# A change to a kernel

A Trainium2 kernel in Tile for eight cores. Each change is traced through the code before it is run; then its result is given, and at the end why.

## The inputs

From the reference program:

~~~python
kernel_name = 'mk_conv_seq_d1_conv_nchw128_a1e073'
_drawn_inputs = setup_float32
def setup_float32(seed: int = 0):
    np.random.seed(seed)
    _w = jnp.asarray
    def _rec_inputs():
        import jax
        import jax.numpy as jnp
        _gk = jax.random.key(0)
        x = -0.000125 + 0.9999 * jax.random.normal(jax.random.fold_in(_gk, 1), (4, 128, 128, 512), jnp.float32)
        return x
    x = _rec_inputs()
    def _L0_conv_setup():
        import jax, jax.numpy as jnp
        import numpy as np
        EPS = 1e-06
        KH, KW = (3, 3)
        def _rmsnorm2d(x, g):
            ms = jnp.mean(jnp.square(x), axis=1, keepdims=True)
            return x * jax.lax.rsqrt(ms + EPS) * g[None, :, None, None]
        key = jax.random.key(0)
        ks = jax.random.split(key, 5)
        B, C, F, T = (4, 128, 128, 512)
        H = 2 * C
        x = jax.random.normal(ks[0], (B, C, F, T), dtype=jnp.float32)
        g_norm = jnp.ones((C,), dtype=jnp.float32)
        w_in = jax.random.normal(ks[1], (2 * H, C), dtype=jnp.float32) * 0.05
        b_in = jnp.zeros((2 * H,), dtype=jnp.float32)
        w_dw = jax.random.normal(ks[2], (H, 1, KH, KW), dtype=jnp.float32) * 0.1
        b_dw = jnp.zeros((H,), dtype=jnp.float32)
        w_out = jax.random.normal(ks[3], (C, H), dtype=jnp.float32) * 0.05
        b_out = jnp.zeros((C,), dtype=jnp.float32)
        return {'x': x, 'g_norm': g_norm, 'w_in': w_in, 'b_in': b_in, 'w_dw': w_dw, 'b_dw': b_dw, 'w_out': w_out, 'b_out': b_out}
    _L0_conv_all = _L0_conv_setup()
    _L0_conv_in = {k: v for k, v in _L0_conv_all.items() if k in ('g_norm', 'w_in', 'b_in', 'w_dw', 'b_dw', 'w_out', 'b_out', )}
    del _L0_conv_all
    return {
        "x": x,
        "L0_conv_g_norm": _L0_conv_in["g_norm"],
        "L0_conv_w_in": _L0_conv_in["w_in"],
        "L0_conv_b_in": _L0_conv_in["b_in"],
        "L0_conv_w_dw": _L0_conv_in["w_dw"],
        "L0_conv_b_dw": _L0_conv_in["b_dw"],
        "L0_conv_w_out": _L0_conv_in["w_out"],
        "L0_conv_b_out": _L0_conv_in["b_out"],
    }
def setup_float32(seed=0):
    import zlib
    import numpy as np
    out = dict(_drawn_inputs(seed))
    spreads = {'L0_conv_g_norm': (1.0, 0.6),
     'L0_conv_b_in': (0.0, 0.8),
     'L0_conv_b_dw': (0.0, 0.1),
     'L0_conv_b_out': (0.0, 0.1)}
    factors = {}
    for name, (base, spread) in spreads.items():
        noise = np.random.default_rng([zlib.crc32(name.encode()), seed]).standard_normal(out[name].shape)
        drawn = base * np.exp(spread * noise) if base else spread * noise
        out[name] = jnp.asarray(drawn.astype(out[name].dtype))
    for name, factor in factors.items():
        out[name] = (out[name] * factor).astype(out[name].dtype)
    return out
def setup_inputs():
    return {k: jnp.asarray(v).astype(jnp.bfloat16) for k, v in setup_float32(0).items()}
~~~

## The kernel

This version passes the check below.

~~~python
import numpy as np
import concourse.bass as bass
from concourse import mybir
from concourse.libnrt import (
    PhysicalAddress,
    get_dma_mask_from_physical,
    logical_to_physical_core_id,
)
BF = mybir.dt.bfloat16
F32 = mybir.dt.float32
ACT = mybir.ActivationFunctionType
ALU = mybir.AluOpType
POOL = mybir.EngineType.Pool
C = 128
T = 512
TP = T + 2
ROWS = 64
G = 4
NCH = ROWS // G
EPS = 1e-6
GROUPS = [list(range(8))]
LAND = 6
ARMS = 512
SEQ = """
square:2 c2:-1 a0:0 b1:0 moments:2 flip:1
c3:-1 spread:1 a1:0 b2:0
c0:0 project:-1 a2:0 b3:0
c1:0 a3:0 b0:1
"""
def input_shard_spec():
    return {"x": (("core_a", "core_b"), None, None, None)}
def _masks_table():
    t = np.zeros((2, 128, 2), np.float32)
    par = (np.arange(128) // 32) % 2
    t[:] = 1.0
    t[0, par == 0, 0] = 0.0
    t[1, par == 1, 1] = 0.0
    return t
def _constant_loads(nc, const, work, ins):
    K, R = {}, {}
    def raw(name, shape, dtype=BF):
        R[name] = work.tile(shape, dtype, name=name)
        return R[name]
    sel = np.zeros((128, 32), np.float32)
    sel[np.arange(128), np.arange(128) % 32] = 1.0
    tables = np.concatenate([np.eye(128, dtype=np.float32), sel[:, 0:4], 0.5 * sel], axis=1)
    nc.scalar.dma_start(raw("tables", [128, 164], F32)[:], nc.inline_tensor(tables, name="tables_d")[:, :])
    nc.scalar.dma_start(
        raw("win_raw", [128, 4, 128])[:], ins["L0_conv_w_in"][:, :].rearrange("(k p) c -> p k c", p=128)
    )
    nc.scalar.dma_start(raw("g16", [128, 1])[:], ins["L0_conv_g_norm"][:].rearrange("(p o) -> p o", o=1))
    raw("bin16", [128, 2, 4])
    bin_v = ins["L0_conv_b_in"][:].rearrange("(s m i c) -> i c s m", s=2, m=4, i=2)
    raw("dw16", [128, 4, 9])
    dw_v = ins["L0_conv_w_dw"][:, :, :, :].rearrange("(m i c) o h w -> i c m (o h w)", m=4, i=2)
    for i in range(2):
        for par in range(2):
            p0 = 64 * i + 32 * par
            for half in range(2):
                nc.gpsimd.dma_start(R["bin16"][p0 : p0 + 32, half, :], bin_v[i, :, half, :])
    for i in range(2):
        for par in range(2):
            p0 = 64 * i + 32 * par
            nc.scalar.dma_start(R["dw16"][p0 : p0 + 32, :, :], dw_v[i])
    nc.scalar.dma_start(raw("wout_raw", [128, 256])[:], ins["L0_conv_w_out"][:, :])
    raw("bdw16", [128, 8])
    for q in range(4):
        nc.gpsimd.dma_start(R["bdw16"][32 * q : 32 * q + 32, :], ins["L0_conv_b_dw"][:].rearrange("(g p) -> p g", p=32))
    nc.gpsimd.dma_start(raw("bo16", [128, 1])[:], ins["L0_conv_b_out"][:].rearrange("(p o) -> p o", o=1))
    return K, R
def _norm_constants(nc, const, work, K):
    K["ones"] = const.tile([128, 1], BF, name="ones")
    nc.vector.memset(K["ones"][:], 1.0 / 128.0)
    K["mhalf"] = const.tile([128, 16], F32, name="mhalf")
    nc.vector.memset(K["mhalf"][:], -0.5)
    warm = work.tile([128, 1], F32, name="warm")
    nc.scalar.activation(warm[:], K["mhalf"][:, 0:1], ACT.Silu)
def _gate_constants(nc, const, work, psum, K, R):
    K["eye"] = const.tile([128, 128], BF, name="eye")
    nc.vector.tensor_copy(K["eye"][:], R["tables"][:, 0:128])
    K["pick"] = const.tile([128, 4, 128], BF, name="pick")
    nc.vector.tensor_copy(K["pick"][:], R["tables"][:, 128:132].unsqueeze(2).to_broadcast([128, 4, 128]))
    g = work.tile([128, 1], F32, name="g")
    nc.vector.tensor_copy(g[:], R["g16"][:])
    K["win"] = const.tile([128, 512], BF, name="win")
    for k in range(4):
        tp = psum.tile([128, 128], BF, name="tp", tag="b")
        nc.tensor.transpose(tp[:], R["win_raw"][:, k, :], K["eye"][:])
        nc.vector.tensor_scalar(K["win"][:, 128 * k : 128 * k + 128], tp[:], g[:, 0:1], None, ALU.mult)
    K["b_in"] = const.tile([128, 2, 4], F32, name="b_in")
    nc.vector.tensor_copy(K["b_in"][:, 0, :], R["bin16"][:, 0, :])
    nc.vector.tensor_scalar(K["b_in"][:, 1, :], R["bin16"][:, 1, :], 0.5, None, ALU.mult)
def _conv_constants(nc, const, work, K, R):
    wsel = work.tile([128, 4, 2, 3, 2], BF, name="wsel")
    nc.vector.memset(wsel[:], 0.0)
    for i in range(2):
        for par in range(2):
            p0 = 64 * i + 32 * par
            for ab in range(2):
                for q in range(2):
                    kf = 2 * ab + par - q
                    if 0 <= kf <= 2:
                        nc.vector.tensor_copy(
                            wsel[p0 : p0 + 32, :, ab, :, q], R["dw16"][p0 : p0 + 32, :, 3 * kf : 3 * kf + 3]
                        )
    K["taps"] = const.tile([128, 4, 2, 3, 64], BF, name="taps")
    nc.vector.tensor_tensor(
        K["taps"][:].rearrange("p m a t (q c) -> p (m a t q) c", q=2),
        R["tables"][:, 132:164].unsqueeze(1).to_broadcast([128, 48, 32]),
        wsel[:].rearrange("p m a t q -> p (m a t q)").unsqueeze(2).to_broadcast([128, 48, 32]),
        ALU.mult,
    )
    K["b_dw"] = const.tile([128, 8], F32, name="b_dw")
    nc.vector.tensor_copy(K["b_dw"][:], R["bdw16"][:])
def _project_constants(nc, const, work, psum, K, R):
    wrep = work.tile([128, 8, 4, 32], BF, name="wrep")
    for q in range(4):
        nc.vector.tensor_copy(wrep[:, :, q, :], R["wout_raw"][:].rearrange("p (g c) -> p g c", g=8))
    K["wout"] = const.tile([128, 8, 128], BF, name="wout")
    for k in range(8):
        tp = psum.tile([128, 128], BF, name="tp", tag="b")
        nc.tensor.transpose(tp[:], wrep[:, k, :, :].rearrange("p q c -> p (q c)"), K["eye"][:])
        nc.scalar.copy(K["wout"][:, k, :], tp[:])
    K["b_out"] = const.tile([128, 1], F32, name="b_out")
    nc.vector.tensor_copy(K["b_out"][:], R["bo16"][:])
def kernel(tc, ins, outs):
    nc = tc.nc
    x, out = ins["x"], outs[0]
    out_v = out[:, :, :, :].rearrange("b c (h f) t -> c b h (f t)", h=2)
    pid_sp = nc.sync.partition_id()
    half = nc.sync.snap(pid_sp % 2)
    masks_d = nc.inline_tensor(_masks_table(), name="mask_table")
    xv = x[:, :, :, :].rearrange("b c f t -> (b c) f t")
    with (
        tc.sbuf_pool(name="const", bufs=1) as const,
        tc.sbuf_pool(name="setup", bufs=1) as work,
        tc.sbuf_pool(name="land", bufs=1) as landp,
        tc.sbuf_pool(name="xin", bufs=6) as xin,
        tc.sbuf_pool(name="sqp", bufs=1) as sqp,
        tc.sbuf_pool(name="xnp", bufs=2) as xnp,
        tc.sbuf_pool(name="sig", bufs=2) as sig,
        tc.sbuf_pool(name="thp", bufs=3) as thp,
        tc.sbuf_pool(name="yp", bufs=3) as ypool,
        tc.sbuf_pool(name="zp", bufs=7) as zpool,
        tc.sbuf_pool(name="ob", bufs=4) as obp,
        tc.psum_pool(name="ps", bufs=4) as psum,
    ):
        duo = lambda name: psum.tile([128, 2, T], F32, name=name, tag="b")
        K, R = _constant_loads(nc, const, work, ins)
        masks = const.tile([128, 2], F32, name="masks")
        r4s = [const.tile([128, 4, 32], BF, name=f"r4_{s}") for s in range(2)]
        for t in r4s:
            nc.gpsimd.memset(t[:], 0.0)
        land = [landp.tile([128, 7, 2 * T], BF, name=f"land{s}") for s in range(LAND)]
        _norm_constants(nc, const, work, K)
        xs, sqs, ts, xns, ys, zs, ths = {}, {}, {}, {}, {}, {}, {}
        last = NCH - 1
        h0 = lambda k: 1 if k < 0 else 0
        def load(k):
            xg = xs[k] = xin.tile([128, G, T], BF, name="xg")
            if k < 0:
                nc.sync.dma_start(xg[:, 2:3, :], xv[:, bass.ds(half * 63, 1), :])
                nc.sync.dma_start(xg[:, 3:4, :], xv[:, bass.ds(half * 64, 1), :])
            elif k < NCH - 1:
                nc.sync.dma_start(xg[:], xv[:, bass.ds(half * 64 + 4 * k + 1, 4), :])
            else:
                nc.sync.dma_start(xg[:, 0:3, :], xv[:, bass.ds(half * 64 + 4 * k + 1, 3), :])
                nc.sync.dma_start(xg[:, 3:4, :], xv[:, bass.ds(half * 63 + 64, 1), :])
        def square(k):
            sq = sqs[k] = sqp.tile([128, G, T], BF, name="sq")
            r0 = 2 * h0(k)
            nc.vector.tensor_tensor(sq[:, r0:, :], xs[k][:, r0:, :], xs[k][:, r0:, :], ALU.mult)
        def flip(k):
            rt = duo("rt")[:, 0, 0:128]
            nc.tensor.matmul(rt, r4s[k % 2][:].rearrange("p r q -> p (r q)"), K["eye"][:], start=True, stop=True)
            t = ts[k] = sig.tile([128, 128], BF, name="rts")
            nc.scalar.copy(t[:], rt)
        def moments(k):
            ms = duo("ms")[:, 0, 0 : 4 * G]
            sq = sqs.pop(k)
            r0 = 2 * h0(k)
            for r in range(r0, 4):
                for q in range(4):
                    j = 4 * r + q
                    nc.tensor.matmul(ms[:, j : j + 1], sq[:, r, 128 * q : 128 * q + 128], K["ones"][:], start=True, stop=True)
            mse = sig.tile([128, 4 * G], F32, name="mse")
            nc.vector.tensor_scalar(mse[:, 4 * r0 :], ms[:, 4 * r0 :], EPS, None, ALU.add)
            nc.gpsimd.tensor_tensor(
                r4s[k % 2][:, r0:, 0:4], mse[:, 4 * r0 :].rearrange("p (r q) -> p r q", q=4),
                K["mhalf"][:, 4 * r0 :].rearrange("p (r q) -> p r q", q=4), ALU.pow,
            )
        def spread(k):
            t = ts.pop(k)
            hs = range(h0(k), 2)
            ps = {h: duo("ps") for h in hs}
            for q in range(4):
                for h in hs:
                    for j in range(2):
                        r = 2 * h + j
                        nc.tensor.matmul(
                            ps[h][:, j, 128 * q : 128 * q + 128], K["pick"][32 * r : 32 * r + 32, q, :],
                            t[32 * r : 32 * r + 32, :], start=True, stop=True, tile_position=(32 * r, 0),
                        )
            xn = xns[k] = xnp.tile([128, G, T], BF, name="xn")
            for h in hs:
                nc.vector.tensor_tensor(xn[:, 2 * h : 2 * h + 2, :], xs[k][:, 2 * h : 2 * h + 2, :], ps[h][:], ALU.mult)
        def gate_matmuls(p, k, m, s):
            xn = xns[k]
            for pair in range(h0(k), 2):
                for i in range(2):
                    for par in range(2):
                        o = 64 * i + 32 * par
                        c0 = 256 * s + 64 * m + 32 * i
                        nc.tensor.matmul(
                            p[o : o + 32, pair, :], K["win"][:, c0 : c0 + 32], xn[:, 2 * pair + par, :],
                            start=True, stop=True, tile_position=(0, o),
                        )
        def gate_b(k, m):
            if m == 0:
                ys[k] = ypool.tile([128, 4, 2, TP], BF, name="y")
                nc.gpsimd.memset(ys[k][:, :, :, 0:2], 0.0)
            p0 = h0(k)
            p = duo("pb")
            gate_matmuls(p, k, m, 1)
            th = ths[k, m] = thp.tile([128, 2, T], F32, name="th")
            nc.scalar.activation(th[:, p0:, :], p[:, p0:, :], ACT.Tanh, bias=K["b_in"][:, 1, m : m + 1], scale=0.5)
            nc.vector.tensor_scalar(th[:, p0:, :], th[:, p0:, :], 1.0, None, ALU.add)
        def gate_a(k, m):
            y, p0 = ys[k], h0(k)
            p = duo("pa")
            gate_matmuls(p, k, m, 0)
            th = ths.pop((k, m))
            nc.vector.scalar_tensor_tensor(
                y[:, m, p0:, 2:TP], p[:, p0:, :], K["b_in"][:, 0, m : m + 1], th[:, p0:, :], ALU.add, ALU.mult
            )
            edge = 0 if k < 0 else 1 if k == last else None
            if edge is not None:
                nc.vector.tensor_scalar(y[:, m, 1, 2:TP], y[:, m, 1, 2:TP], masks[:, edge : edge + 1], None, ALU.mult)
        def conv(k, m):
            yp, yc = ys[k - 1], ys[k]
            cs = duo("cs")
            for ab in range(2):
                for kt in range(3):
                    for j in range(2):
                        src = yp[:, m, 1] if j + ab == 0 else yc[:, m, j + ab - 1]
                        for i in range(2):
                            nc.tensor.matmul(
                                cs[64 * j : 64 * j + 64, i, :], K["taps"][64 * i : 64 * i + 64, m, ab, kt, :],
                                src[64 * i : 64 * i + 64, kt : kt + T],
                                start=(ab == 0 and kt == 0), stop=(ab == 1 and kt == 2), tile_position=(64 * i, 64 * j),
                            )
            z = zs[k, m] = zpool.tile([128, 2, T], BF, name="z")
            for i in range(2):
                g = 2 * m + i
                nc.scalar.activation(z[:, i, :], cs[:, i, :], ACT.Silu, bias=K["b_dw"][:, g : g + 1])
        def project(k):
            os_ = [duo(f"o{h}") for h in range(2)]
            for g in range(8):
                z = zs[k, g // 2]
                for r in range(4):
                    nc.tensor.matmul(
                        os_[r // 2][:, r % 2, :], K["wout"][32 * r : 32 * r + 32, g, :], z[32 * r : 32 * r + 32, g % 2, :],
                        start=(g == 0), stop=(g == 7), tile_position=(32 * r, 0),
                    )
            obs = [obp.tile([128, 2, T], BF, name="ob") for h in range(2)]
            shifted = lambda r: xs[k - 1][:, 3, :] if r == 0 else xs[k][:, r - 1, :]
            for h in range(2):
                ob = obs[h]
                if k >= last - 1:
                    for j in range(2):
                        nc.vector.scalar_tensor_tensor(
                            ob[:, j, :], os_[h][:, j, :], K["b_out"][:, 0:1], shifted(2 * h + j), ALU.add, ALU.add
                        )
                    continue
                nc.scalar.activation(ob[:], os_[h][:], ACT.Identity, bias=K["b_out"][:, 0:1])
                if h == 0:
                    for j in range(2):
                        nc.gpsimd.tensor_tensor(ob[:, j, :], ob[:, j, :], shifted(j), ALU.add)
                else:
                    nc.gpsimd.tensor_tensor(ob[:], ob[:], xs[k][:, 1:3, :], ALU.add)
            if k < last:
                return [(4 * k + 2 * h, obs[h][:]) for h in range(2)]
            return [(4 * k + r, obs[r // 2][:, r % 2 : r % 2 + 1, :]) for r in range(4)]
        pieces = [0]
        def exchange(k, parts):
            bufs = []
            for _, ob in parts:
                bufs.append(land[pieces[0] % LAND][:, :, 0 : ob.shape[1] * T])
                pieces[0] += 1
            with tc.collective(
                replica_groups=GROUPS, shared_outs=bufs, sems=len(parts), stream=("s", k % 2), alternate_barrier_sems=True
            ) as cc:
                for arm in tc.SwitchCoreId([POOL], n=ARMS):
                    rank = arm.logical % 8
                    base = arm.logical - rank
                    phys = [logical_to_physical_core_id(base + r, arm.node_id_4, trn_type="TRN2") for r in range(8)]
                    if rank:
                        dst = PhysicalAddress.from_phys(phys[0], node_id=arm.node_id_4)
                        for (_, ob), buf, sem in zip(parts, bufs, cc.sems):
                            cc.remote_dma(
                                buf[:, rank - 1, :], ob.rearrange("p r t -> p (r t)"),
                                remote_sem=sem, pid=dst.pnc, routing_id=dst.rid,
                                dma_engine_mask=get_dma_mask_from_physical(phys[rank], phys[0]),
                            )
                    else:
                        total = sum(bin(get_dma_mask_from_physical(phys[r], phys[0])).count("1") for r in range(1, 8))
                        cc.wait_entry_barrier(synchronizes=bufs)
                        for buf, sem in zip(bufs, cc.sems):
                            cc.wait_inc(sem, total, acquire=[buf])
            with tc.If(pid_sp == 0):
                for f, ob in parts:
                    nc.sync.dma_start(out_v[:, 0, 0, f * T : (f + ob.shape[1]) * T], ob.rearrange("p r t -> p (r t)"))
                for (f, ob), buf in zip(parts, bufs):
                    f0, f1 = f * T, (f + ob.shape[1]) * T
                    nc.sync.dma_start(out_v[:, 0, 1, f0:f1], buf[:, 0, :])
                    for b in range(1, 4):
                        nc.sync.dma_start(out_v[:, b, :, f0:f1], buf[:, 2 * b - 1 : 2 * b + 1, :])
        for k in range(-1, 1):
            load(k)
        nc.sync.dma_start(
            masks[:], masks_d[:, :, :].rearrange("h p m -> (h p) m")[bass.ds(half * 128, 128), :]
        )
        load(1)
        with tc.manual_schedule(engines={mybir.EngineType.PE, mybir.EngineType.Activation, mybir.EngineType.DVE}):
            for j in range(-3, NCH + 1):
                if 2 <= j + 3 <= last:
                    load(j + 3)
                for op in SEQ.split():
                    name, ch = op.split(":")
                    k = j + int(ch)
                    if not (0 if name[0] == "c" or name == "project" else -1) <= k <= last:
                        continue
                    if name == "square":
                        square(k)
                    elif name == "moments":
                        moments(k)
                        if k == -1:
                            _gate_constants(nc, const, work, psum, K, R)
                    elif name == "flip":
                        flip(k)
                    elif name == "spread":
                        spread(k)
                    elif name[0] == "b":
                        gate_b(k, int(name[1]))
                    elif name[0] == "a":
                        gate_a(k, int(name[1]))
                        if k == -1 and name == "a1":
                            _conv_constants(nc, const, work, K, R)
                        if k == 0 and name == "a1":
                            _project_constants(nc, const, work, psum, K, R)
                    elif name[0] == "c":
                        conv(k, int(name[1]))
                    elif name == "project":
                        exchange(k, project(k))
~~~

## The check

Each version is built for the chip and then run in the instruction-level simulator with its race detector on. The run must end, and the outputs must be finite and agree with the reference within bounds. A version can fail by a data race, a semaphore race, a deadlock, NaN or inf, wrong values, a read of memory that it has not written, or a refusal by the build. The simulator fills memory that was never written with NaN and refuses most reads of bytes that still belong to an earlier tile. Tile gives a tile its slot at its first write; tiles of one tag take their slots in the order in which the code first writes them, while other ready work may be reordered; a deadlock over slots is found when the kernel is built.

## Change 1, to the kernel above

~~~diff
--- before.py
+++ after.py
@@ -22,9 +22,9 @@
 LAND = 6
 ARMS = 512
 SEQ = """
-square:2 c2:-1 a0:0 b1:0 moments:2 flip:1
-c3:-1 spread:1 a1:0 b2:0
-c0:0 project:-1 a2:0 b3:0
+c2:-1 a0:0 b1:0 flip:1
+c3:-1 sp0:1 a1:0 b2:0 moments:2
+c0:0 sp1:1 project:-1 a2:0 b3:0 square:3
 c1:0 a3:0 b0:1
 """
 def input_shard_spec():
@@ -53,20 +53,20 @@
     bin_v = ins["L0_conv_b_in"][:].rearrange("(s m i c) -> i c s m", s=2, m=4, i=2)
     raw("dw16", [128, 4, 9])
     dw_v = ins["L0_conv_w_dw"][:, :, :, :].rearrange("(m i c) o h w -> i c m (o h w)", m=4, i=2)
-    for i in range(2):
-        for par in range(2):
-            p0 = 64 * i + 32 * par
-            for half in range(2):
-                nc.gpsimd.dma_start(R["bin16"][p0 : p0 + 32, half, :], bin_v[i, :, half, :])
-    for i in range(2):
-        for par in range(2):
-            p0 = 64 * i + 32 * par
-            nc.scalar.dma_start(R["dw16"][p0 : p0 + 32, :, :], dw_v[i])
-    nc.scalar.dma_start(raw("wout_raw", [128, 256])[:], ins["L0_conv_w_out"][:, :])
+    blocks = [(i, 64 * i + 32 * par) for i in range(2) for par in range(2)]
+    for i, p0 in blocks:
+        nc.scalar.dma_start(R["bin16"][p0 : p0 + 32, :, :].rearrange("p s m -> p (s m)"), bin_v[i])
+    raw("wout_raw", [128, 256])
     raw("bdw16", [128, 8])
-    for q in range(4):
-        nc.gpsimd.dma_start(R["bdw16"][32 * q : 32 * q + 32, :], ins["L0_conv_b_dw"][:].rearrange("(g p) -> p g", p=32))
-    nc.gpsimd.dma_start(raw("bo16", [128, 1])[:], ins["L0_conv_b_out"][:].rearrange("(p o) -> p o", o=1))
+    raw("bo16", [128, 1])
+    def late():
+        for i, p0 in blocks:
+            nc.sync.dma_start(R["dw16"][p0 : p0 + 32, :, :], dw_v[i])
+        for q in range(4):
+            nc.sync.dma_start(R["bdw16"][32 * q : 32 * q + 32, :], ins["L0_conv_b_dw"][:].rearrange("(g p) -> p g", p=32))
+        nc.sync.dma_start(R["wout_raw"][:], ins["L0_conv_w_out"][:, :])
+        nc.sync.dma_start(R["bo16"][:], ins["L0_conv_b_out"][:].rearrange("(p o) -> p o", o=1))
+    R["late"] = late
     return K, R
 def _norm_constants(nc, const, work, K):
     K["ones"] = const.tile([128, 1], BF, name="ones")
@@ -189,21 +189,21 @@
                 r4s[k % 2][:, r0:, 0:4], mse[:, 4 * r0 :].rearrange("p (r q) -> p r q", q=4),
                 K["mhalf"][:, 4 * r0 :].rearrange("p (r q) -> p r q", q=4), ALU.pow,
             )
-        def spread(k):
-            t = ts.pop(k)
-            hs = range(h0(k), 2)
-            ps = {h: duo("ps") for h in hs}
+        def spread(k, h):
+            if h < h0(k):
+                return
+            t = ts[k]
+            ps = duo("ps")
             for q in range(4):
-                for h in hs:
-                    for j in range(2):
-                        r = 2 * h + j
-                        nc.tensor.matmul(
-                            ps[h][:, j, 128 * q : 128 * q + 128], K["pick"][32 * r : 32 * r + 32, q, :],
-                            t[32 * r : 32 * r + 32, :], start=True, stop=True, tile_position=(32 * r, 0),
-                        )
-            xn = xns[k] = xnp.tile([128, G, T], BF, name="xn")
-            for h in hs:
-                nc.vector.tensor_tensor(xn[:, 2 * h : 2 * h + 2, :], xs[k][:, 2 * h : 2 * h + 2, :], ps[h][:], ALU.mult)
+                for j in range(2):
+                    r = 2 * h + j
+                    nc.tensor.matmul(
+                        ps[:, j, 128 * q : 128 * q + 128], K["pick"][32 * r : 32 * r + 32, q, :],
+                        t[32 * r : 32 * r + 32, :], start=True, stop=True, tile_position=(32 * r, 0),
+                    )
+            if k not in xns:
+                xns[k] = xnp.tile([128, G, T], BF, name="xn") if k >= 0 else work.tile([128, G, T], BF, name="xn_halo")
+            nc.vector.tensor_tensor(xns[k][:, 2 * h : 2 * h + 2, :], xs[k][:, 2 * h : 2 * h + 2, :], ps[:], ALU.mult)
         def gate_matmuls(p, k, m, s):
             xn = xns[k]
             for pair in range(h0(k), 2):
@@ -312,43 +312,53 @@
                     nc.sync.dma_start(out_v[:, 0, 0, f * T : (f + ob.shape[1]) * T], ob.rearrange("p r t -> p (r t)"))
                 for (f, ob), buf in zip(parts, bufs):
                     f0, f1 = f * T, (f + ob.shape[1]) * T
-                    nc.sync.dma_start(out_v[:, 0, 1, f0:f1], buf[:, 0, :])
-                    for b in range(1, 4):
-                        nc.sync.dma_start(out_v[:, b, :, f0:f1], buf[:, 2 * b - 1 : 2 * b + 1, :])
+                    nc.sync.dma_start(out_v[:, 1:4, 0, f0:f1], buf[:, 1:7:2, :])
+                    nc.sync.dma_start(out_v[:, :, 1, f0:f1], buf[:, 0:7:2, :])
         for k in range(-1, 1):
             load(k)
         nc.sync.dma_start(
             masks[:], masks_d[:, :, :].rearrange("h p m -> (h p) m")[bass.ds(half * 128, 128), :]
         )
+        R["late"]()
         load(1)
+        load(2)
+        def run(name, k):
+            if not (0 if name[0] == "c" or name == "project" else -1) <= k <= last:
+                return
+            if name == "square":
+                square(k)
+            elif name == "moments":
+                moments(k)
+            elif name == "flip":
+                flip(k)
+            elif name[0:2] == "sp":
+                spread(k, int(name[2]))
+            elif name[0] == "b":
+                gate_b(k, int(name[1]))
+            elif name[0] == "a":
+                gate_a(k, int(name[1]))
+            elif name[0] == "c":
+                conv(k, int(name[1]))
+            elif name == "project":
+                exchange(k, project(k))
+        def run_all(ops, j):
+            for op in ops.split():
+                name, ch = op.split(":")
+                k = j + int(ch)
+                if j == 0 and name in ("b1", "b2", "b3"):
+                    m = name[1]
+                    run("b" + m, -1)
+                    run("a" + m, -1)
+                run(name, k)
         with tc.manual_schedule(engines={mybir.EngineType.PE, mybir.EngineType.Activation, mybir.EngineType.DVE}):
-            for j in range(-3, NCH + 1):
-                if 2 <= j + 3 <= last:
+            run_all("square:-1 moments:-1 square:0 moments:0", 0)
+            _gate_constants(nc, const, work, psum, K, R)
+            run_all("square:1 flip:-1 sp1:-1 b0:-1 a0:-1 flip:0 sp0:0 sp1:0 moments:1 b0:0", 0)
+            _conv_constants(nc, const, work, K, R)
+            run_all("square:2", 0)
+            for j in range(NCH + 1):
+                if 3 <= j + 3 <= last:
                     load(j + 3)
-                for op in SEQ.split():
-                    name, ch = op.split(":")
-                    k = j + int(ch)
-                    if not (0 if name[0] == "c" or name == "project" else -1) <= k <= last:
-                        continue
-                    if name == "square":
-                        square(k)
-                    elif name == "moments":
-                        moments(k)
-                        if k == -1:
-                            _gate_constants(nc, const, work, psum, K, R)
-                    elif name == "flip":
-                        flip(k)
-                    elif name == "spread":
-                        spread(k)
-                    elif name[0] == "b":
-                        gate_b(k, int(name[1]))
-                    elif name[0] == "a":
-                        gate_a(k, int(name[1]))
-                        if k == -1 and name == "a1":
-                            _conv_constants(nc, const, work, K, R)
-                        if k == 0 and name == "a1":
-                            _project_constants(nc, const, work, psum, K, R)
-                    elif name[0] == "c":
-                        conv(k, int(name[1]))
-                    elif name == "project":
-                        exchange(k, project(k))
+                run_all(SEQ, j)
+                if j == 0:
+                    _project_constants(nc, const, work, psum, K, R)
~~~

### Trace

1. Hunks in diff order.
 - `SEQ`: `spread` becomes `sp0`/`sp1`; `moments:2` moves to row 2; `square:3` replaces `square:2`. Tags `sq`, `rts`, `xn`, PSUM `b`.
 - `_constant_loads`: `bin16` by four scalar DMAs; `dw16`, `bdw16`, `wout_raw`, `bo16` deferred to `late()` on sync.
 - `spread(k, h)`: one PSUM tile per half; chunk -1 uses `work` tile `xn_halo`.
 - `exchange`: four output DMAs per piece become two, with stepped slices of `buf`.
 - Driver: `late()`, `load(2)` up front, explicit prologue, chunk -1's gates folded into j=0, and `_project_constants` after j=0.

2. `bin16`. `bin_v` is `"(s m i c) -> i c s m"` with 512 = 2·4·2·32, so `bin_v[i]` is [32, 2, 4]. The destination `rearrange("p s m -> p (s m)")` is [32, 8]. Both hold 256 elements in the order c, s, m. Source steps are c:1, s:256, m:64, and 256 = 4·64, so s and m form one run of 8 at step 64. The element pairing is right: column 4s+m gets b_in[256s+64m+32i+c], which the old per-half DMA also gave. Does the builder demand equal ranks? The Trainium skill does not say, and no printed line tests it. This stays an open risk rather than a finding. The four blocks start at 0, 32, 64 and 96, so all partitions are written. The elements are 2 bytes and neither cast nor transposed, so the skill's DMA page, which ties casts and accumulates to GpSimd, raises no objection to the scalar queue.

3. `late()`. Are those bytes written under the same names before the first read? `raw("wout_raw", ...)`, `raw("bdw16", ...)` and `raw("bo16", ...)` only create the tiles. `R["late"]()` runs before `load(1)`, outside and ahead of the manual schedule. The readers are `_conv_constants` (`dw16`, `bdw16`) and `_project_constants` (`wout_raw`, `bo16`), both later in the code. `dw16` is covered by the four `blocks`, and `bdw16` by `32 * q` for q = 0..3. No bytes are missing, and Tile makes the DMA-to-DVE dependencies. Closed by the call's position.

4. Prologue in order: square -1, moments -1, square 0, moments 0, gate constants, square 1, flip -1, sp1 -1, b0 -1, a0 -1, flip 0, sp0 0, sp1 0, moments 1, b0 0, conv constants, square 2.
 - `sq` has one slot. Each square follows the previous chunk's moments: square 1 after moments 0, square 2 after moments 1.
 - `r4s[1]` is written by moments -1, read by flip -1, then rewritten by moments 1. `r4s[0]` is written by moments 0 and read by flip 0. For k=-1 only rows 2:4 are written; rows 0:2 hold the `memset(t[:], 0.0)`, so flip -1 reads no NaN.
 - `eye`, `pick`, `win` and `b_in` come from `_gate_constants`, before flip -1.

5. j=0 body, expanded: a0(0); b1(-1), a1(-1), b1(0); flip 1; sp0(1); a1(0); b2(-1), a2(-1), b2(0); moments 2; c0(0); sp1(1); a2(0); b3(-1), a3(-1), b3(0); square 3; c1(0); a3(0); b0(1). `c2:-1`, `c3:-1` and `project:-1` give k=-1 and fall to the bound 0. Does the `j == 0` test fire in the prologue calls? They name only `b0`, so it does not.
 - c0(0) needs `ys[-1]` and `ys[0]` at m=0: a0(-1) and a0(0) precede it. c1(0) needs a1(-1) and a1(0): both done. At j=1, c2(0) and c3(0) need m=2,3 of both, finished in j=0.
 - `ys[-1]` has only pair 1 written, and conv(0) reads `yp[:, m, 1]` only. Columns 0:2 are memset in `gate_b` at m=0.
 - `th`, three slots: each b(-1) is followed by its a(-1), so at most two are live.

6. Steady state, j=5: c2(4), a0(5), b1(5), flip 6, c3(4), sp0(6), a1, b2, moments 7, c0(5), sp1(6), project 4, a2, b3, square 8, c1(5), a3, b0(6).
 - moments 7 uses sq 7 from j=4; square 8 follows it, so the single slot turns over in order.
 - flip 6 reads `r4s[0]`, written by moments 6 at j=4; moments 7 writes `r4s[1]`, last read by flip 5 at j=4.
 - xn 6 takes the slot of xn 4, whose last reader a3(4) was at j=4. b0(6) follows both halves.
 - y 6 takes the slot of y 3. Its last readers are c2(4) and c3(4), which come before b0(6) here.
 - `ts[k]` is no longer popped, yet its last reader sp1(6) precedes flip 7, and the slot belongs to flip 8.
 - z: z(5,0) plus four z(4,·) are live at project 4, five of seven.

7. Input slots, `xin` bufs=6. Loads -1..2 come first, then load 3 at j=0. load(5) at j=2 reuses xs[-1]'s slot, last read as `shifted(0)` in project(0) at j=1. In general load(j+3) needs xs[j-3], last read by project(j-2) at j-1. The last load is 15 at j=12; square 15 is at the end of j=12. j=16 runs c2(15), c3(15), project 15. No slot wait closes a cycle.

8. Spread and PSUM. Tag `b` has four slots of two banks. `ps[:, j]` with r=2h+j sends row tile 32r to bank j, one row tile per bank, so the skill's PSUM rule against two row tiles in one bank is kept. Nothing accumulates: every matmul is `start=True, stop=True` on its own 128 columns. For k=-1, `sp1` alone writes rows 2:4 of `xn_halo`, and `gate_matmuls` reads pairs from `h0(k)=1`, rows 2 and 3. Its name is unique in `work`, so no rotation touches it. Each PSUM tile is drained by ACT or DVE in the same program order, with project's two the most that the written order needs at once; likely no slot deadlock results.

9. Space: `xn_halo` adds 4096 B. `land` 86016, `xin` 24576, `sqp` 4096, `xnp` 8192, `sig` 640, `thp` 12288, `yp` 24672, `zp` 14336, `ob` 8192 give 183008. Constants near 8.4K and setup near 4.6K bring about 196K, then about 200K bytes with the halo. The limit of about 208 KiB is over 5 KiB away.

10. Output DMAs. Rank 2b+h lands in `buf[:, rank-1]`. h=1 gives 0, 2, 4, 6 = `0:7:2`, paired with `out_v[:, :, 1]` b=0..3. h=0, b=1..3 gives 1, 3, 5 = `1:7:2`, paired with `out_v[:, 1:4, 0]`. Shapes are [128,4,F] and [128,3,F]. (b=0, h=0) still comes from `ob`. All eight shares are written once, inside the land row. The collective's waits `cc.wait_inc(sem, total, acquire=[buf])` are untouched, and land rotation still counts two pieces per chunk, four at the last.

11. GpSimd still receives the pow before the flip that needs it: moments(k+2) in one trip, flip in the next. Exchange k is opened on every core alike, ahead of that core's own waits in its arm, so likely no peer waits for work behind its own wait.

12. Weighing: ordering, slots, indices and coverage close. The riskiest new access is the rotated halo path through `xn_halo` and the folded a/b(-1), closed by `if j == 0 and name in ("b1", "b2", "b3")` ahead of c1(0). What remains is the unequal rank of the `bin16` DMA, which could only end as a build refusal; no printed line shows one. The forecast is a pass.

Verdict before the run: it passes the check (chance of passing: 72 in 100).

### Result

The version passed the check.

## Why change 1 passed

A near version deadlocked:

~~~text
concourse.bass_interp.DeadlockException: Deadlock detected!
Tile y_2007 (needed by I-2008, InstMemset from kernel.py::221) is waiting for a slot of tag 'y' (without tag= or offset=, a tile's tag is its name) of pool 'yp' (bufs=3); all of that tag's slots are held by y_261, y_323, y_583.
Tile xg_2021 (needed by I-2022, InstDMACopy from kernel.py::165) is waiting for a slot of tag 'xg' (without tag= or offset=, a tile's tag is its name) of pool 'xin' (bufs=6); all of that tag's slots are held by xg_164, xg_167, xg_180, xg_182, xg_357, xg_629.
[cut]
~~~

From that version to this one:

~~~diff
--- before.py
+++ after.py
@@ -203,5 +203,5 @@
                     )
             if k not in xns:
-                xns[k] = xnp.tile([128, G, T], BF, name="xn")
+                xns[k] = xnp.tile([128, G, T], BF, name="xn") if k >= 0 else work.tile([128, G, T], BF, name="xn_halo")
             nc.vector.tensor_tensor(xns[k][:, 2 * h : 2 * h + 2, :], xs[k][:, 2 * h : 2 * h + 2, :], ps[:], ALU.mult)
         def gate_matmuls(p, k, m, s):
@@ -313,6 +313,6 @@
                 for (f, ob), buf in zip(parts, bufs):
                     f0, f1 = f * T, (f + ob.shape[1]) * T
-                    nc.sync.dma_start(out_v[:, 0, 1, f0:f1], buf[:, 0, :])
-                    nc.sync.dma_start(out_v[:, 1:4, :, f0:f1], buf[:, 1:7, :].rearrange("p (b h) n -> p b h n", h=2))
+                    nc.sync.dma_start(out_v[:, 1:4, 0, f0:f1], buf[:, 1:7:2, :])
+                    nc.sync.dma_start(out_v[:, :, 1, f0:f1], buf[:, 0:7:2, :])
         for k in range(-1, 1):
             load(k)
~~~

The place most likely to break is the slot of chunk -1's normalised tile. In trip j=0 the order is a1(-1), `sp0:1`, b2(-1), a2(-1), b3(-1), a3(-1). Tag `xn` of `xnp` has two slots. With chunk -1 in that tag, xn(-1) and xn(0) fill them, so the DVE multiply of sp0(1), the first write of xn(1), needs xn(-1)'s slot. That slot is free only after the PE matmuls of a3(-1), which come later.

Those matmuls cannot arrive. The PSUM tiles of sp0(1), a1(0), a2(-1) and moments(2) are each drained by the blocked multiply or by DVE work ordered behind it, and they take all four `b` slots. `work.tile([128, G, T], BF, name="xn_halo")` breaks the cycle: xn(1) takes a free slot.

The near version deadlocked without that line; its other differing hunk only regroups output DMAs, which write no tile and so wait for no slot. Its printed waits are probably downstream: likely y(2) behind y(-1), y(0), y(1), and the load of chunk 5 behind six held `xg` tiles. The `xn` wait itself is likely among the cut lines. The first kernel kept chunk -1 in `xnp` safely, because a3(-1) was issued in trip j=-1 and `spread:1` for chunk 1 only in j=0. The deciding rule is the check's: a slot is given at first write, and a slot cycle is found at build.

On a chip. No chip run of this version is shown, and a pass in the simulator leaves that open.

The trace in hindsight. Step 8 decided it, with "so no rotation touches it", but never traced what xn(1) would have waited for. Step 6 tests `xn` only in a middle trip. Step 7 puts square 15 "at the end of j=12", but c1(12), a3(12) and b0(13) follow it in that trip; nothing turns on this. Step 12 names the right access, though it calls the unrotated `xn_halo` "rotated", but credits `if j == 0 and name in ("b1", "b2", "b3")`; that line puts a2(-1) and a3(-1) after sp0(1), which creates the need for the separate tile. Step 9 has "Constants near 8.4K"; padded to 32 bytes they are 8160, and the halo total is 199904, still below the limit of about 208 KiB. The pass settles step 2's doubt about unequal ranks and step 10's stepped slices for the builder and simulator. No step rested on left-out lines.

To carry over. When a prologue chunk's work is folded into a later trip under a manual schedule, check each rotated tag at that trip: the next tile's first write must not come before the last reader of the tile whose slot it takes if that reader cannot run until work ordered behind the blocked write has run, as here through the four `b` slots.
